# A change to a kernel

A Trainium2 kernel in raw Bass. Each change is traced through the code before it is run; then its result is given, and at the end why.

## The inputs

From the reference program:

~~~python
kernel_name = 'mk_vit_tower_cls_d2_tok_img1024_r4_7c70e9'
~~~

The reference program's inputs, by name, type and shape:

~~~text
x: float32 [32, 3, 96, 96]
cls_tok: float32 [1, 1, 256]
L0_tok_W: float32 [256, 768]
L0_tok_b: float32 [256]
L0_tok_cls_token: float32 [1, 1, 256]
L0_tok_pos_embed: float32 [1, 37, 256]
L0_attn_Wq: float32 [256, 256]
L0_attn_Wk: float32 [256, 256]
L0_attn_Wv: float32 [256, 256]
L0_attn_Wo: float32 [256, 256]
L0_ffn_w_gate: float32 [8, 256]
L0_ffn_w_in: float32 [8, 1024, 256]
L0_ffn_w_out: float32 [8, 256, 1024]
L1_attn_Wq: float32 [256, 256]
L1_attn_bq: float32 [256]
L1_attn_Wk: float32 [256, 256]
L1_attn_bk: float32 [256]
L1_attn_Wv: float32 [128, 256]
L1_attn_bv: float32 [128]
L1_attn_Wqv: float32 [512, 256]
L1_attn_bqv: float32 [512]
L1_attn_Ws: float32 [1, 48]
L1_attn_bs: float32 [1]
L1_attn_Wf: float32 [256, 256]
L1_attn_bf: float32 [256]
L1_attn_Wr1: float32 [512, 256]
L1_attn_br1: float32 [512]
L1_attn_Wr2: float32 [256, 512]
L1_attn_br2: float32 [256]
L1_attn_g1: float32 [256]
L1_attn_b1: float32 [256]
L1_attn_g2: float32 [256]
L1_attn_b2: float32 [256]
L1_ffn_W_fc: float32 [1024, 256]
L1_ffn_ln_w: float32 [1024]
L1_ffn_ln_b: float32 [1024]
L1_ffn_W_proj: float32 [256, 1024]
~~~

## The kernel

This version passes the check below. Parts that the changes do not touch are left out, as marked.

~~~python
from contextlib import ExitStack
import numpy as np
import concourse.bass as bass
from concourse import mybir
F32 = mybir.dt.float32
F32R = mybir.dt.float32r
BF16 = mybir.dt.bfloat16
ALU = mybir.AluOpType
ACT = mybir.ActivationFunctionType
AX = mybir.AxisListType.X
B, IMG, PATCH, CIN = 32, 96, 16, 3
D, H, HD, E, HID = 256, 16, 16, 8, 1024
S = (IMG // PATCH) ** 2 + 2
G = 3
R = G * S
T = -(-B // G)
LAST_SKIP = (G * T - B) * S
P = 128
NP = CIN * PATCH * PATCH // P
DC = D // P
HC = HID // P
RK = 8
QK = 32
HF = H // 2
VW = RK * HD
VE = VW + RK + 1
EPS = 1e-5
LOG_ZERO = -30000.0
MASKED = -1e30
SCALE = HD ** -0.5
CI, CH, CB, CT, CC, CS, CK, CM = np.cumsum([0, P, HF, G, E * E, HD, HD, 4]).tolist()
CW = CM + HF * S
G1, B1, G2, B2, BQ, BK, BR1, LNB, BQV, WSQ = np.cumsum([0, 2, 2, 2, 2, 2, 2, 4, HC, 4]).tolist()
VC = WSQ + 1
TOK, POS, BV, BF, BR2, WSO, BS = np.cumsum([0, D, D, VW, D, D, HD]).tolist()
RW = BS + 1
A_P, A_QKV, A_O, A_END = np.cumsum([0, NP * D, DC * 3 * D, DC * D]).tolist()
W2 = VW + RK + H
C_QK, C_V, C_G, C_F, C_R1, C_R2, C_END = np.cumsum([0, DC * 2 * D, DC * W2, DC * E, DC * D, DC * 2 * D, 4 * D]).tolist()
CHUNK = C_END // E
PV_GROUPS = [(0, 3), (3, 3), (6, 3), (9, 3), (12, 2), (14, 2)]
GS = 12
MS = 11
def constants():
    c = np.zeros((P, CW), np.float32)
    c[:, CI:CI + P] = np.eye(P)
    p = np.arange(P)
    c[:, CH:CH + HF] = p[:, None] // HD == np.arange(HF)
    c[:, CB:CB + G] = np.where(p[:, None] // S == np.arange(G), 0.0, LOG_ZERO)
    c[:, CT:CT + E * E] = (np.arange(E)[None, :] < np.arange(E)[:, None]).astype(np.float32).ravel()
    inv = (np.float32(1.0) / np.float32(10000.0) ** (np.arange(0, HD, 2, dtype=np.float32) / np.float32(HD)))
    ang = (p % S).astype(np.float32)[:, None] * inv.astype(np.float32)[None, :]
    c[:, CC:CC + HD] = np.concatenate([np.cos(ang), np.cos(ang)], 1)
    c[:, CS:CS + HD] = np.concatenate([-np.sin(ang), np.sin(ang)], 1)
    c[:, CK:CK + 4] = p[:, None] // QK == np.arange(4)
    c[:, CM:] = np.tile(np.where(np.arange(S)[None, :] > (p % S)[:, None], MASKED, 0.0), (1, HF))
    return c
def stand(eng, passed):
    eng.sem_inc(passed, 1)
def since(eng, sem, value):
    if not isinstance(value, int) or value > 0:
        eng.wait_ge(sem, value)
def vit_tower(nc, x_tiles, consts, vectors, rows, w_a, w_c, wqv, w_in, w_out, fc, proj, lnw, out):
    with ExitStack() as ctx:
        def sb(name, shape, dt=F32):
            return ctx.enter_context(nc.sbuf_tensor(name, shape, dt))
        def sems(names):
            return [ctx.enter_context(nc.semaphore(n)) for n in names.split()]
        cst = sb("cst", [P, CW])
# ... lines 70 to 73 left out
        wa = sb("wa", [P, 2, A_END], F32R)
        wc = sb("wc", [P, 2, C_END], F32R)
        we_h = sb("we_h", [P, DC, E, D], F32R)
        we_l = sb("we_l", [P, DC, E, D], F32R)
        ebuf = sb("ebuf", [P, 2, HC * D])
# ... lines 79 to 82 left out
        k_exp = sb("k_exp", [P, 2, HF, R])
        q_exp = sb("q_exp", [P, 2, G, R + S])
        sc = sb("sc", [P, H, S])
# ... lines 86 to 94 left out
        x2 = sb("x2", [P, D])
        r2 = sb("r2", [P, D])
        x3 = sb("x3", [P, D])
# ... lines 98 to 100 left out
        cmask = sb("cmask", [P, HF * S], BF16)
        half = sb("half", [P, 1])
        ones = sb("ones", [P, P])
        small = sb("small", [P, 6 * 20])
        smax = sb("smax", [P, H])
        rinv0 = sb("rinv0", [P, H])
        gl = sb("gl", [P, 8, E])
        g8 = sb("g8", [P, 2, E, E])
        qvs = sb("qvs", [P, T, H])
        cb = sb("cb", [P, H])
        vtab = sb("vtab", [P, VW + RK])
# ... lines 112 to 118 stand in the diff
        qk_rows = raw[:, T * D:(T + 2) * D]
        r_rows = raw[:, (T + 2) * D:(T + 4) * D]
        ptf = pt[:].rearrange("p h r -> p (h r)")
        r32 = x_raw[:, 0:4 * R]
        y4 = x_raw[:, 4 * R:6 * R].rearrange("p (c r) -> p c r", c=DC)
        rh = xs[:, 0, 0:4 * R].rearrange("p (j r) -> p j r", j=4)
        rl = xs[:, 1, 0:4 * R].rearrange("p (j r) -> p j r", j=4)
# ... lines 126 to 136 stand in the diff
        score = ctx.enter_context(nc.psum_tensor("score", [P, 2, 512], F32))
        tb = [ctx.enter_context(nc.psum_tensor(f"tb{i}", [P, 512], F32)) for i in range(2)]
        bz = ctx.enter_context(nc.psum_tensor("bz", [P, 512], F32))
        bk2 = lambda i: score[:, i, :]
        cst_in, vec_in, row_in, wp_in, wqkv_in, wo_in, wc_in, wqv_in, x_in, expert_in, fc_in, lnw_in, stored = sems(
            "cst_in vec_in row_in wp_in wqkv_in wo_in wc_in wqv_in x_in expert_in fc_in lnw_in stored")
        init, table, wa_hi, wa_lo, wc_split, x_split, prep, prep_mm = sems(
            "init table wa_hi wa_lo wc_split x_split prep prep_mm")
        patch_mm, embedded, qkv_mm, roped_parts, roped, v0_ready, qkT_mm = sems(
            "patch_mm embedded qkv_mm roped_parts roped v0_ready qkT_mm")
        q_ready, k_ready, s_mm, s_max, shifted, exps, pt_mm, pt_even, pt_odd = sems(
            "q_ready k_ready s_mm s_max shifted exps pt_mm pt_even pt_odd")
        pv0_mm, rinv0_ready, o_ready, wo_mm, res0 = sems("pv0_mm rinv0_ready o_ready wo_mm res0")
        combined, we_hi, we_lo = sems("combined we_hi we_lo")
        gate_mm, gate_step, gate_exp, moe_mm, moe_scaled, moe_acc = sems(
            "gate_mm gate_step gate_exp moe_mm moe_scaled moe_acc")
        qk1_mm, v1_mm, qk1_out, qkT1_mm, v1_ready, v1_moved, pv1_mm, pv1_out, mix_step, mix_exp, x1_kept = sems(
# ... lines 154 to 161 stand in the diff
            return dict(stat=stat, rstd=rstd, normed=normed, at=small[:, at * 20:(at + 1) * 20])
        def turn_place(name):
            mm, hi, lo = sems(f"{name}_mm {name}_hi {name}_lo")
            return dict(mm=mm, hi=hi, lo=lo)
        nA, n1, n2, n3, n4 = (norm_place(f"norm{i}", i) for i in range(5))
        nD = norm_place("normD", 5)
        tA, tO, t1, t2, t3, t4, tD = (turn_place(n) for n in ("xT", "oT", "c1T", "c2T", "attT", "c3T", "dT"))
        aff2, aff4 = sems("aff2 aff4")
        dve_passed, gp_passed = sems("dve_passed gp_passed")
        block = ctx.enter_context(nc.Block())
        @block.sync
        def _(sp):
            sp.dma_start(x_raw[:], x_tiles[0]).then_inc(x_in, 16)
            sp.dma_start(raw[:, A_P:A_QKV], w_a[:, A_P:A_QKV]).then_inc(wp_in, 16)
            sp.dma_start(row[:], rows).then_inc(row_in, 16)
            sp.dma_start(cst[:], consts).then_inc(cst_in, 16)
            sp.dma_start(raw[:, A_QKV:A_O], w_a[:, A_QKV:A_O]).then_inc(wqkv_in, 16)
            sp.dma_start(raw[:, A_O:A_END], w_a[:, A_O:A_END]).then_inc(wo_in, 16)
            sp.dma_start(vec[:], vectors).then_inc(vec_in, 16)
            sp.dma_start(ptf[:, 0:4 * D], wqv).then_inc(wqv_in, 16)
            def load_expert(e):
                sp.dma_start(ebuf[:, 0, :], w_in[e]).then_inc(expert_in, 16)
                sp.dma_start(ebuf[:, 1, :], w_out[e]).then_inc(expert_in, 16)
            def load_x(t):
                sp.wait_ge(x_split, 2 * t)
                sp.dma_start(x_raw[:], x_tiles[t]).then_inc(x_in, 16)
            load_expert(0)
            sp.wait_ge(wa_hi, 3)
            sp.wait_ge(wa_lo, 3)
            sp.dma_start(raw[:], w_c).then_inc(wc_in, 16)
            load_x(1)
            with sp.Fori(1, E) as t:
                load_x(t + 1)
                sp.wait_ge(combined, t)
                load_expert(t)
            load_x(E + 1)
            load_x(E + 2)
# ... lines 199 to 206 stand in the diff
            sp.wait_ge(done, T)
            sp.dma_start(out[B * S - (R - LAST_SKIP):B * S, :], h[LAST_SKIP:R, T - 1, :]).then_inc(stored, 16)
            sp.wait_ge(stored, 16 * T)
        @block.gpsimd
        def _(gp):
            gp.memset(half[:], -0.5).then_inc(init, 1)
            gp.memset(ones[:], 1.0).then_inc(init, 1)
# ... lines 214 to 216 left out
            def split_x(t):
# ... lines 218 to 222 left out
                gp.tensor_tensor(xs[:, 1, :], x_raw[:], xs[:, 0, :].bitcast(F32), ALU.subtract).then_inc(x_split, 1)
            def rstd(n, t, sem=None):
                gp.wait_ge(n["stat"], 3 * t + 3)
                gp.tensor_tensor(n["at"][0:R, 9:10], n["at"][0:R, 8:9], half[0:R], ALU.pow).then_inc(n["rstd"], 1)
            def a_step(t, split=True):
# ... lines 228 to 232 left out
                gp.tensor_tensor(rq[0:R], rc[0:R], rs[0:R], ALU.add).then_inc(roped, 1)
# ... lines 234 to 237 left out
            def a_step_wc(t):
# ... lines 239 to 242 left out
                gp.tensor_tensor(wc[:, 1, part], raw[:, part], wc[:, 0, part].bitcast(F32), ALU.subtract).then_inc(wc_split, 1)
# ... lines 244 to 248 left out
            def c1_add(t, experts):
                for e in experts:
# ... lines 251 to 255 left out
                    gp.tensor_tensor(h[0:R, t, :], h[0:R, t, :], scaled[0:R, e % 4, :], ALU.add).then_inc(moe_acc, 1)
            def c2_keep(t):
                gp.wait_ge(n2["normed"], t + 1)
                stand(gp, gp_passed)
                gp.tensor_tensor(x1b[0:R, t, :], x1[0:R], row[0:R, BF:BF + D], ALU.add).then_inc(x1_kept, 1)
            def c3_h(t):
                gp.wait_ge(n4["normed"], t + 1)
                gp.tensor_tensor(r2[0:R], r2[0:R], row[0:R, BR2:BR2 + D], ALU.add).then_inc(h_r2, 1)
                gp.wait_ge(h_r2, 2 * t + 1)
                stand(gp, gp_passed)
                gp.tensor_tensor(h[0:R, t, :], h[0:R, t, :], r2[0:R], ALU.add).then_inc(h_r2, 1)
# ... lines 267 to 282 left out
                    c1_add(i - 1, range(4, E))
            for i in range(5):
                c_step(i, 0, i)
            with gp.Fori(5, T) as i:
                c_step(i, 0, 4)
            for i in range(T, T + 4):
                c_step(i, i - T + 1, 4)
# ... lines 290 to 296 stand in the diff
            gp.wait_ge(bw_ready, 1)
            def d_step(i, first, last):
                on = [first <= k <= last for k in range(3)]
                if on[0]:
                    rstd(nD, i)
                if on[1]:
                    d2(i - 1)
# ... lines 304 to 309 left out
        def _(act):
            for i, (a, b, s) in enumerate(((A_P, A_QKV, wp_in), (A_QKV, A_O, wqkv_in), (A_O, A_END, wo_in))):
                act.wait_ge(s, 16)
                act.activation(wa[:, 0, a:b], raw[:, a:b], ACT.Copy).then_inc(wa_hi, 1)
            def turn_hi(tp, xh, src, t, free=None):
# ... lines 315 to 317 left out
                act.activation(xh[:], src, ACT.Copy).then_inc(tp["hi"], 1)
            def two(x):
                return x.rearrange("p (c r) -> p c r", c=DC)
            def affine_hi(tp, aff, y, xh, src, g, b, t, free):
                act.wait_ge(tp["mm"], t + 1)
                since(act, tp["lo"], t)
                for c in range(DC):
                    act.activation(y[:, c, :], src[:, c, :], ACT.Identity, bias=vec[:, b + c:b + c + 1],
                                   scale=vec[:, g + c:g + c + 1]).then_inc(aff, 1)
                act.wait_ge(aff, 2 * t + 2)
                since(act, *free)
                act.activation(xh[:], y[:], ACT.Copy).then_inc(tp["hi"], 1)
            def a1_x(t):
                turn_hi(tA, xth[0], two(bk[0][:, 256:256 + 2 * R]), t, (qkv_mm, t))
            def a1_v(t):
                act.wait_ge(qkv_mm, t + 1)
                since(act, pv0_mm, t)
                act.activation(v0[0:R, :, 0:HD], bk[2][0:R, 0:D].rearrange("p (h d) -> p h d", h=H),
                               ACT.Copy).then_inc(v0_ready, 1)
            def a1_q(t):
                act.wait_ge(qkT_mm, t + 1)
                since(act, s_mm, t)
                for f in range(2):
                    act.activation(qd(f),
                                   bk[2][:, f * R:(f + 1) * R].rearrange("p (b s) -> p b s", b=G),
                                   ACT.Copy).then_inc(q_ready, 1)
            def qd(f):
                return q_exp[:, f, :, 0:S]
            def softmax_exp(n):
                act.wait_ge(shifted, 2 * n + 2)
                since(act, pt_mm, 4 * n)
                for b in range(G):
                    act.activation(p_exp[0:R, :, b * S:(b + 1) * S], sc[0:R], ACT.Exp,
                                   bias=cst[0:R, CB + b:CB + b + 1], scale=SCALE).then_inc(exps, 1)
            def pt_out(n, free, groups):
                for g in groups:
# ... lines 354 to 356 left out
                    act.activation(pt[0:R, 4 * g:4 * g + 4, :], tb[g % 2][0:R, 0:4 * R].rearrange("p (h r) -> p h r", h=4),
                                   ACT.Copy).then_inc(pt_odd if g % 2 else pt_even, 1)
            def a2_o(t):
                turn_hi(tO, xth[1], two(bk2(1)[:, 0:2 * R]), t, (wo_mm, t))
            def expert_hi(e):
                act.wait_ge(combined, e + 1)
                act.activation(we_h[:, :, e, :], bz[:].rearrange("p (m n) -> p m n", m=DC), ACT.Copy).then_inc(we_hi, 1)
# ... lines 364 to 391 left out
            def c2_x(t):
                affine_hi(t2, aff2, y2, xth[1], two(tb[0][:, 0:2 * R]), G1, B1, t, (v1_mm, t))
            def c2_rows(t):
                act.wait_ge(qk1_mm, t + 1)
                since(act, qkT1_mm, t)
                act.activation(qk_rows[0:R], tb[1][0:R, :], ACT.Copy).then_inc(qk1_out, 1)
            def c3_rows(t):
                act.wait_ge(wr1_mm, t + 1)
                since(act, r1T_mm, t)
                act.activation(r_rows[0:R], bz[0:R, :], ACT.Copy).then_inc(wr1_out, 1)
            def c2_q(t):
                act.wait_ge(qkT1_mm, t + 1)
                for f in range(2):
                    act.activation(qd(f), tb[0][:, f * R:(f + 1) * R].rearrange("p (b s) -> p b s", b=G),
# ... lines 406 to 411 left out
            def c2_pv(t, groups):
                for g in groups:
# ... lines 414 to 417 left out
                    act.activation(o1[0:R, h0:h0 + k, :],
                                   score[0:R, g % 2, 0:k * VE].rearrange("p (h d) -> p h d", h=k), ACT.Copy).then_inc(pv1_out, 1)
# ... lines 420 to 422 left out
            def c3_att(t):
                turn_hi(t3, xth[2], two(bz[:, 0:2 * R]), t, (wr1_mm, t))
            def c3_x(t):
                affine_hi(t4, aff4, y4, xth[2], two(bz[:, 0:2 * R]), G2, B2, t, (wf_mm, t + 1))
            def c3_relu(t):
                act.wait_ge(r1T_mm, t + 1)
                since(act, relu_lo, t)
                for j in range(4):
                    act.activation(r32[:, j * R:(j + 1) * R], bz[:, j * R:(j + 1) * R], ACT.Relu,
                                   bias=vec[:, BR1 + j:BR1 + j + 1]).then_inc(relu_32, 1)
            def c1_scale(t, pairs):
                for p in pairs:
                    act.wait_ge(moe_mm, 4 * t + p + 1)
                    act.wait_ge(gate_step, GS * t + GS)
                    for e in (2 * p, 2 * p + 1):
                        since(act, moe_acc, E * t + e - 3)
                        act.activation(scaled[0:R, e % 4, :], bk[1 + p % 2][0:R, (e % 2) * D:(e % 2 + 1) * D], ACT.Copy,
                                       scale=gl[0:R, 7, e:e + 1]).then_inc(moe_scaled, 1)
# ... lines 441 to 473 left out
                if on[1]:
                    c1_scale(i - 1, (3,))
                if on[0]:
                    c1_x(i)
            for i in range(5):
                c_step(i, 0, i)
            with act.Fori(5, T) as i:
# ... lines 481 to 493 stand in the diff
                    act.wait_ge(gT_mm, 2 * t + q + 1)
                    if q == 0:
                        since(act, proj_mm, t)
                    act.activation(gth[:, 4 * q:4 * q + 4, :], score[:, q, 0:4 * R].rearrange("p (c r) -> p c r", c=4),
                                   ACT.Copy).then_inc(gT_hi, 1)
            def d_step(i, first, last):
                on = [first <= k <= last for k in range(3)]
# ... lines 501 to 513 left out
        def _(dve):
            V = nc.vector
            def moments(*places):
# ... lines 517 to 519 left out
                for n, src, dst, t, free in places:
                    dve.wait_ge(n["stat"], 3 * t + 1)
                    stand(dve, dve_passed)
                    V.bn_aggr(n["at"][0:R, 6:8], n["at"][0:R, 0:6]).then_inc(n["stat"], 1)
                for n, src, dst, t, free in places:
                    dve.wait_ge(n["stat"], 3 * t + 2)
                    V.tensor_scalar(n["at"][0:R, 8:9], n["at"][0:R, 7:8], EPS, None, ALU.add).then_inc(n["stat"], 1)
            def normed(*places):
                for n, src, dst, t, free in places:
                    dve.wait_ge(n["rstd"], t + 1)
                    since(dve, *free)
                    V.tensor_scalar(dst, src, n["at"][0:R, 6:7], n["at"][0:R, 9:10], ALU.subtract, ALU.mult).then_inc(n["normed"], 1)
# ... lines 532 to 536 left out
            def turn_lo(tp, xh, xl, src, t):
                dve.wait_ge(tp["hi"], t + 1)
                V.tensor_tensor(xl[:], src, xh[:].bitcast(F32), ALU.subtract).then_inc(tp["lo"], 1)
            def affine_lo(tp, y, xh, xl, t):
                dve.wait_ge(tp["hi"], t + 1)
                V.tensor_tensor(xl[:], y[:], xh[:].bitcast(F32), ALU.subtract).then_inc(tp["lo"], 1)
            dve.wait_ge(init, 5)
            dve.wait_ge(row_in, 16)
            V.tensor_tensor(row[0:R, TOK:TOK + D], row[0:R, TOK:TOK + D], row[0:R, POS:POS + D], ALU.add).then_inc(table, 1)
            for i, (a, b) in enumerate(((A_P, A_QKV), (A_QKV, A_O), (A_O, A_END))):
                dve.wait_ge(wa_hi, i + 1)
                V.tensor_tensor(wa[:, 1, a:b], raw[:, a:b], wa[:, 0, a:b].bitcast(F32), ALU.subtract).then_inc(wa_lo, 1)
            dve.wait_ge(cst_in, 16)
            V.tensor_copy(idb[:], ident).then_inc(table, 1)
            V.tensor_copy(cmask[:], cst[:, CM:CW]).then_inc(table, 1)
            def a1_embed(t):
                dve.wait_ge(patch_mm, t + 1)
                V.tensor_tensor(h[0:R, t, :], bk[0][0:R, 0:D], row[0:R, TOK:TOK + D], ALU.add).then_inc(embedded, 1)
                dve.wait_ge(embedded, t + 1)
                norms((nA, h[0:R, t, :], xn[0:R], t, (tA["mm"], t)))
            def a1_x(t):
                turn_lo(tA, xth[0], xtl[0], two(bk[0][:, 256:256 + 2 * R]), t)
            def a1_rope(t):
                dve.wait_ge(qkv_mm, t + 1)
                since(dve, roped, t)
                qk = bk[1][0:R, :].rearrange("p (h d) -> p h d", d=HD)
                cos = cst[0:R, CC:CC + HD].unsqueeze(1).broadcast_to([R, 2 * H, HD])
                V.tensor_tensor(rc[0:R].rearrange("p (h d) -> p h d", d=HD), qk, cos, ALU.mult).then_inc(roped_parts, 1)
                for i in range(2):
                    a, b = i * HD // 2, (1 - i) * HD // 2
                    sin = cst[0:R, CS + a:CS + a + HD // 2].unsqueeze(1).broadcast_to([R, 2 * H, HD // 2])
                    V.tensor_tensor(rs[0:R].rearrange("p (h d) -> p h d", d=HD)[:, :, a:a + HD // 2],
                                    qk[:, :, b:b + HD // 2], sin, ALU.mult).then_inc(roped_parts, 1)
            def a1_k(t):
                dve.wait_ge(qkT_mm, t + 1)
                since(dve, s_mm, t)
                for f in range(2):
                    kT = bk[1][:, f * R:(1 + f) * R].unsqueeze(1).broadcast_to([P, HF, R])
                    V.tensor_tensor(k_exp[:, f], kT, hmask, ALU.mult).then_inc(k_ready, 1)
            def softmax_shift(n):
                dve.wait_ge(s_mm, n + 1)
                s = score[0:R, :, 0:HF * S].rearrange("p f (h j) -> p f h j", j=S)
# ... lines 579 to 581 left out
                for f in range(2):
                    V.tensor_tensor(sc[0:R, f * HF:(f + 1) * HF, :], s[:, f],
                                    smax[0:R, f * HF:(f + 1) * HF].unsqueeze(2).broadcast_to([R, HF, S]),
                                    ALU.subtract).then_inc(shifted, 1)
            def pt_out(n, free):
                for g in (1, 3):
# ... lines 588 to 590 left out
                    V.tensor_copy(pt[0:R, 4 * g:4 * g + 4, :],
                                  tb[1][0:R, 0:4 * R].rearrange("p (h r) -> p h r", h=4)).then_inc(pt_odd, 1)
            def a2_o(t):
                dve.wait_ge(pv0_mm, t + 1)
                o = score[0:R, 0, 0:H * (HD + 1)].rearrange("p (h d) -> p h d", h=H)
# ... lines 596 to 598 left out
                V.tensor_tensor(att[0:R].rearrange("p (h d) -> p h d", h=H), o[:, :, 0:HD],
                                rinv0[0:R].unsqueeze(2).broadcast_to([R, H, HD]), ALU.mult).then_inc(o_ready, 1)
            def a2_lo(t):
                turn_lo(tO, xth[1], xtl[1], two(bk2(1)[:, 0:2 * R]), t)
            def a2_res(t):
                dve.wait_ge(wo_mm, t + 1)
                V.tensor_tensor(h[0:R, t, :], bk2(1)[0:R, 256:512], h[0:R, t, :], ALU.add).then_inc(res0, 1)
            def expert_lo(e):
                dve.wait_ge(we_hi, e + 1)
                V.tensor_tensor(we_l[:, :, e, :], bz[:].rearrange("p (m n) -> p m n", m=DC),
                                we_h[:, :, e, :].bitcast(F32), ALU.subtract).then_inc(we_lo, 1)
# ... lines 610 to 618 left out
            for c in range(DC):
                V.tensor_tensor(tmp[:, c * VW:(c + 1) * VW].rearrange("p (r d) -> p r d", r=RK),
                                wv[:, c, 0:VW].rearrange("p (r d) -> p r d", r=RK), wso.broadcast_to([P, RK, HD]),
                                ALU.mult).then_inc(table, 1)
            V.tensor_tensor(tmp[:, 2 * VW:3 * VW].rearrange("p (r d) -> p r d", r=RK),
                            row[:, BV:BV + VW].rearrange("p (r d) -> p r d", r=RK), wso.broadcast_to([P, RK, HD]),
                            ALU.mult).then_inc(table, 1)
            dve.wait_ge(table, 6)
            V.tensor_reduce(wv[:, :, VW:VW + RK], tmp[:, 0:2 * VW].rearrange("p (c r d) -> p c r d", c=DC, r=RK),
                            AX, ALU.add).then_inc(prep, 1)
            V.tensor_reduce(vtab[:, VW:VW + RK], tmp[:, 2 * VW:3 * VW].rearrange("p (r d) -> p r d", r=RK),
                            AX, ALU.add).then_inc(prep, 1)
            V.tensor_copy(vtab[:, 0:VW], row[:, BV:BV + VW]).then_inc(prep, 1)
            bl = tmp[:, 3 * VW:3 * VW + 4]
            V.tensor_scalar(bl, cst[:, CK:CK + 4], vec[:, WSQ:WSQ + 1], float(QK) ** -0.5, ALU.mult, ALU.mult).then_inc(table, 1)
            dve.wait_ge(table, 7)
            for c in range(4):
                V.tensor_scalar(tmp[:, 3 * VW + 4 + 4 * c:3 * VW + 8 + 4 * c], bl, vec[:, BQV + c:BQV + c + 1], None,
                                ALU.mult).then_inc(table, 1)
            dve.wait_ge(prep_mm, 1)
            V.tensor_copy(wv[:, :, VW + RK:W2], bz[:, 0:2 * H].rearrange("p (c h) -> p c h", c=DC)).then_inc(prep, 1)
            V.tensor_scalar(cb[:], bz[:, 2 * H:3 * H], row[:, BS:BS + 1], None, ALU.add).then_inc(prep, 1)
# ... lines 641 to 668 left out
            def place3(t):
                dve.wait_ge(n2["normed"], t + 1)
                return n3, x1[0:R], x2[0:R], t, (t2["mm"], t)
            def place4(t):
# ... lines 673 to 675 left out
                V.tensor_tensor(r2[0:R], bz[0:R, 256:512], x1b[0:R, t, :], ALU.add).then_inc(r2_ready, 1)
                dve.wait_ge(r2_ready, t + 1)
                return n4, r2[0:R], x3[0:R], t, (t4["mm"], t)
            def c1_x(t):
                turn_lo(t1, xth[0], xtl[0], two(bk[0][:, 0:2 * R]), t)
            def c2_v_move(t):
                dve.wait_ge(v1_ready, 2 * t + 2)
                since(dve, pv1_mm, 6 * t)
                V.tensor_copy(v1[0:R, 0:VE - 1], v1_next[0:R]).then_inc(v1_moved, 1)
            def gate(t, k):
# ... lines 686 to 688 left out
                before = cst[0:R, CT:CT + E * E].rearrange("p (a b) -> p a b", a=E)
# ... lines 690 to 698 left out
                elif k == 2:
                    ins = V.tensor_scalar(g[:, 2, :], g[:, 0, :], g[:, 1, 0:1], None, ALU.subtract)
# ... lines 701 to 704 left out
                elif k == 5:
                    ins = V.tensor_tensor(g8[0:R, 1], g8[0:R, 1], before, ALU.mult)
                elif k == 6:
                    ins = V.tensor_tensor(g8[0:R, 0], g8[0:R, 0], g8[0:R, 1], ALU.add)
                elif k == 7:
                    ins = V.tensor_reduce(g[:, 4, :], g8[0:R, 0], AX, ALU.add)
                elif k == 8:
                    dve.wait_ge(gate_exp, t + 1)
                    ins = V.scalar_tensor_tensor(g[:, 5, :], g[:, 4, :], 1.5, g[:, 3, :], ALU.is_lt, ALU.mult)
                elif k == 9:
                    ins = V.tensor_reduce(g[:, 6, 0:1], g[:, 5, :], AX, ALU.add)
                elif k == 10:
                    ins = V.reciprocal(g[:, 6, 1:2], g[:, 6, 0:1])
                else:
                    ins = V.tensor_scalar(g[:, 7, :], g[:, 5, :], g[:, 6, 1:2], None, ALU.mult)
# ... lines 720 to 722 left out
            def c2_k(t, halves):
                dve.wait_ge(qkT1_mm, t + 1)
                for f in halves:
                    kT = tb[1][:, f * R:(1 + f) * R].unsqueeze(1).broadcast_to([P, HF, R])
                    V.scalar_tensor_tensor(k_exp[:, f], kT, vec[:, BK + f:BK + f + 1], hmask,
                                           ALU.add, ALU.mult).then_inc(k_ready, 1)
            def c2_v(t):
                dve.wait_ge(v1_mm, t + 1)
                since(dve, v1_moved, t)
                V.tensor_tensor(v1_next[0:R], tb[0][0:R, 2 * R:2 * R + VE - 1], vtab[0:R], ALU.add).then_inc(v1_ready, 1)
                V.tensor_tensor(qvs[0:R, t, :], tb[0][0:R, 2 * R + VE - 1:2 * R + W2], cb[0:R], ALU.add).then_inc(v1_ready, 1)
            def mix(t, k):
# ... lines 735 to 740 left out
                rden, top, rsum = (mr[0:R, i] for i in range(3))
# ... lines 742 to 747 left out
                elif k == 1:
                    ins = V.tensor_tensor(c, o1[0:R, :, VW:VW + RK], over(rden), ALU.mult)
                elif k == 2:
                    dve.wait_ge(v1_ready, 2 * t + 2)
                    ins = V.tensor_tensor(c, c, over(qvs[0:R, t, :]), ALU.add)
                elif k == 3:
                    ins = V.tensor_reduce(top, c, AX, ALU.max)
                elif k == 4:
                    ins = V.tensor_tensor(c, c, over(top), ALU.subtract)
                elif k == 5:
                    dve.wait_ge(mix_exp, t + 1)
                    ins = V.tensor_reduce(top, ex, AX, ALU.add)
                elif k == 6:
                    ins = V.reciprocal(rsum, top)
                elif k == 7:
                    ins = V.tensor_tensor(rsum, rsum, rden, ALU.mult)
                elif k == 8:
                    ins = V.tensor_tensor(w, ex, over(rsum), ALU.mult)
                elif k == 9:
                    ins = V.tensor_tensor(o, o, w.unsqueeze(3).broadcast_to([R, H, RK, HD]), ALU.mult)
                else:
# ... lines 769 to 771 left out
                    ins = V.tensor_reduce(att[0:R].rearrange("p (h d) -> p h d", h=H), o.rearrange("p h r d -> p h d r"),
                                          AX, ALU.add)
                ins.then_inc(mix_step, 1)
            def c3_att(t):
                turn_lo(t3, xth[2], xtl[2], two(bz[:, 0:2 * R]), t)
            def c3_x(t):
                affine_lo(t4, y4, xth[2], xtl[2], t)
            def c3_relu(t):
# ... lines 780 to 783 left out
                V.tensor_tensor(rl[:], r32.rearrange("p (j r) -> p j r", j=4), rh[:].bitcast(F32), ALU.subtract).then_inc(relu_lo, 1)
            def c3_res(t):
                dve.wait_ge(wr2_mm, t + 1)
                dve.wait_ge(h_r2, 2 * t + 2)
                V.tensor_tensor(h[0:R, t, :], bz[0:R, 0:D], h[0:R, t, :], ALU.add).then_inc(res1, 1)
# ... lines 789 to 836 left out
            for i in range(2):
                V.tensor_reduce(th[:, i:i + 1], ebuf[:, i, :], AX, ALU.add, apply_absolute_value=True).then_inc(tern, 1)
            dve.wait_ge(tern_mm, 1)
            V.tensor_scalar(th[:, 2:4], tb[0][:, 0:2], 0.5 / (D * HID), 0.5e-6, ALU.mult, ALU.add).then_inc(tern, 1)
            dve.wait_ge(tern, 3)
            V.tensor_scalar(th[:, 4:6], th[:, 2:4], -1.0, None, ALU.mult).then_inc(tern, 1)
            dve.wait_ge(tern, 4)
            dve.wait_ge(wo_mm, T)
            for i in range(2):
                V.tensor_scalar(wa[:, i, 0:HC * D], ebuf[:, i, :], th[:, 4 + i:5 + i], None, ALU.is_lt).then_inc(tern, 1)
            dve.wait_ge(tern, 6)
            for i in range(2):
                V.scalar_tensor_tensor(wa[:, i, 0:HC * D], ebuf[:, i, :], th[:, 2 + i:3 + i],
                                       wa[:, i, 0:HC * D].bitcast(F32), ALU.is_gt, ALU.subtract).then_inc(tern, 1)
# ... lines 851 to 858 left out
                norms((nD, h[0:R, t, :], xn[0:R], t, (tD["mm"], t) if not isinstance(t, int) or t else (t1["mm"], T)))
            def d1_x(t):
                turn_lo(tD, xth[0], xtl[0], two(bk[0][:, 0:2 * R]), t)
            def d2_norm(t):
                st = mx[0:R, 0, 0:12]
                for q in range(2):
                    dve.wait_ge(gelu, 2 * t + q + 1)
# ... lines 866 to 876 stand in the diff
                    V.tensor_tensor(gtl[:, 4 * q:4 * q + 4, :], score[:, q, 0:4 * R].rearrange("p (c r) -> p c r", c=4),
# ... lines 878 to 892 stand in the diff
                    d2_lo(i - 2)
                if on[0]:
                    d1_norm(i)
                if on[1]:
                    d2_norm(i - 1)
                if on[2]:
                    d2_out(i - 2)
# ... lines 900 to 908 left out
        def _(pe):
            def mm3(dst, lh, ll, rh_, rl_, first, last):
                pe.matmul(dst, lh, rh_, start=first, stop=False)
                pe.matmul(dst, lh, rl_, start=False, stop=False)
                return pe.matmul(dst, ll, rh_, start=False, stop=last)
            def product(dst, xh, xl, w, at, width, cols):
                a, b = cols
                for c in range(DC):
                    o = at + c * width
                    last = mm3(dst, xh[:, c, :], xl[:, c, :], w[:, 0, o + a:o + b], w[:, 1, o + a:o + b], c == 0, c == DC - 1)
                return last
            def turned(dst, x):
                for c in range(DC):
                    last = pe.transpose(dst[:, c * R:(c + 1) * R], x[0:R, c * P:(c + 1) * P], cst[0:R, CI:CI + R])
# ... lines 923 to 926 left out
            def a1_patch(t):
                pe.wait_ge(x_split, 2 * t + 2)
                since(pe, tA["lo"], t)
                for c in range(NP):
                    last = mm3(bk[0][0:R, 0:D], xs[:, 0, c * R:(c + 1) * R], xs[:, 1, c * R:(c + 1) * R],
                               wa[:, 0, A_P + c * D:A_P + (c + 1) * D], wa[:, 1, A_P + c * D:A_P + (c + 1) * D],
# ... lines 933 to 936 left out
            def a1_qkv(t):
# ... lines 938 to 940 left out
                product(bk[1][0:R, :], xth[0], xtl[0], wa, A_QKV, 3 * D, (0, 2 * D))
                product(bk[2][0:R, 0:D], xth[0], xtl[0], wa, A_QKV, 3 * D, (2 * D, 3 * D)).then_inc(qkv_mm, 1)
# ... lines 943 to 947 left out
            def scores(n, causal):
                pe.wait_ge(q_ready, 2 * n + 2)
                pe.wait_ge(k_ready, 2 * n + 2)
                for f in range(2):
                    dst = score[0:R, f, 0:HF * S]
                    if causal:
                        pe.matmul(dst, idb[0:R, 0:R], cmask[0:R], start=True, stop=False)
                    for b in range(G):
                        last = pe.matmul(dst, q_exp[:, f].rearrange("p b x -> p (b x)")[:, b * R:(b + 1) * R],
                                         k_exp[:, f, :, b * S:(b + 1) * S], start=(not causal and b == 0), stop=(b == G - 1))
                last.then_inc(s_mm, 1)
            def turn_p(n):
                pe.wait_ge(exps, 3 * n + 3)
                for g in range(4):
# ... lines 962 to 965 left out
                    for i in range(4):
                        last = pe.transpose(tb[g % 2][0:R, i * R:(i + 1) * R], p_exp[0:R, 4 * g + i, :], cst[0:R, CI:CI + R])
                    last.then_inc(pt_mm, 1)
            def a2_pv(t):
# ... lines 970 to 972 left out
                for i in range(H):
                    last = pe.matmul(score[0:R, 0, i * (HD + 1):(i + 1) * (HD + 1)], pt[0:R, i, :], v0[0:R, i, :],
# ... lines 975 to 978 left out
            def a2_wo(t):
                pe.wait_ge(tO["lo"], t + 1)
                product(bk2(1)[0:R, 256:512], xth[1], xtl[1], wa, A_O, D, (0, D)).then_inc(wo_mm, 1)
            def combine(e, m):
# ... lines 983 to 985 left out
                for c in range(HC):
                    last = pe.matmul(bz[:, m * D:(m + 1) * D], ebuf[:, 0, c * D + m * P:c * D + (m + 1) * P],
                                     ebuf[:, 1, c * D:(c + 1) * D], start=(c == 0), stop=(c == HC - 1))
# ... lines 989 to 992 left out
            pe.wait_ge(table, 3)
# ... lines 994 to 999 left out
            pe.wait_ge(table, 11)
            tmp = p_exp[:].rearrange("p h r -> p (h r)")
            for c in range(4):
                for m in range(DC):
                    pe.matmul(bz[:, m * H + 4 * c:m * H + 4 * c + 4], ptf[:, c * D + m * P:c * D + (m + 1) * P],
                              tmp[:, 3 * VW:3 * VW + 4], start=True, stop=True)
                last = pe.matmul(bz[:, 2 * H + 4 * c:2 * H + 4 * c + 4], ones[:],
# ... lines 1007 to 1038 left out
            def c1_moe(t, pairs):
                for p in pairs:
                    since(pe, moe_scaled, E * t + 2 * (p - 1))
                    for c in range(DC):
                        last = mm3(bk[1 + p % 2][0:R, :], xth[0][:, c, :], xtl[0][:, c, :],
                                   we_h[:, c, 2 * p:2 * p + 2, :].rearrange("p e d -> p (e d)"),
                                   we_l[:, c, 2 * p:2 * p + 2, :].rearrange("p e d -> p (e d)"), c == 0, c == DC - 1)
                    last.then_inc(moe_mm, 1)
            def c2_x(t):
                since(pe, pt_even, 2 * (t + T))
                since(pe, pt_odd, 2 * (t + T))
                turn(t2, tb[0][:, 0:2 * R], x2, n3["normed"], t)
            def c2_qkv(t):
                pe.wait_ge(t2["lo"], t + 1)
                product(tb[1][0:R, :], xth[1], xtl[1], wc, C_QK, 2 * D, (0, 2 * D)).then_inc(qk1_mm, 1)
                product(tb[0][0:R, 2 * R:2 * R + W2], xth[1], xtl[1], wc, C_V, W2, (0, W2)).then_inc(v1_mm, 1)
            def c2_qkT(t):
                pe.wait_ge(qk1_out, t + 1)
                pe.wait_ge(v1_ready, 2 * t + 2)
                turned(tb[0][:, 0:2 * R], qk_rows[:, 0:D])
                turned(tb[1][:, 0:2 * R], qk_rows[:, D:2 * D]).then_inc(qkT1_mm, 1)
            def c2_pv(t, groups):
# ... lines 1061 to 1063 left out
                for g in groups:
# ... lines 1065 to 1067 left out
                    for i in range(k):
                        last = pe.matmul(score[0:R, g % 2, i * VE:(i + 1) * VE], pt[0:R, h0 + i, :], v1[0:R, :],
                                         start=True, stop=True)
                    last.then_inc(pv1_mm, 1)
            def c3_att(t):
                since(pe, res1, t)
                pe.wait_ge(mix_step, MS * t + MS)
                turned(bz[:, 0:2 * R], att).then_inc(t3["mm"], 1)
            def c3_wf(t):
                pe.wait_ge(t3["lo"], t + 1)
                product(bz[0:R, 256:512], xth[2], xtl[2], wc, C_F, D, (0, D)).then_inc(wf_mm, 1)
            def c3_x(t):
                turn(t4, bz[:, 0:2 * R], x3, n4["normed"], t)
            def c3_r1(t):
                pe.wait_ge(t4["lo"], t + 1)
                product(bz[0:R, :], xth[2], xtl[2], wc, C_R1, 2 * D, (0, 2 * D)).then_inc(wr1_mm, 1)
            def c3_r1T(t):
                pe.wait_ge(wr1_out, t + 1)
                turned(bz[:, 0:2 * R], r_rows[:, 0:D])
                turned(bz[:, 2 * R:4 * R], r_rows[:, D:2 * D]).then_inc(r1T_mm, 1)
            def c3_r2(t):
                pe.wait_ge(relu_lo, t + 1)
                for j in range(4):
                    o = C_R2 + j * D
                    last = mm3(bz[0:R, 0:D], rh[:, j, :], rl[:, j, :], wc[:, 0, o:o + D], wc[:, 1, o:o + D], j == 0, j == 3)
# ... lines 1093 to 1137 left out
            pe.wait_ge(tern, 2)
            pe.wait_ge(pt_even, 2 * T)
            pe.matmul(tb[0][:, 0:2], ones[:], th[:, 0:2], start=True, stop=True).then_inc(tern_mm, 1)
            pe.wait_ge(tern, 3)
            for i in range(1, 5):
                c_step(i, 0, i)
            with pe.Fori(5, T) as i:
                c_step(i, 0, 4)
            for i in range(T, T + 4):
                c_step(i, i - T + 1, 4)
            pe.wait_ge(tern, 9)
# ... lines 1149 to 1154 stand in the diff
                pe.wait_ge(tD["lo"], t + 1)
                since(pe, gelu, 2 * t)
                for q in range(2):
                    for c in range(DC):
                        w = fct[:, c, q * 512:(q + 1) * 512]
                        pe.matmul(bk[1 + q][0:R, :], xth[0][:, c, :], w, start=(c == 0), stop=False)
# ... lines 1161 to 1179 stand in the diff
                if on[2]:
                    d2_turn(i - 2)
                if on[1]:
                    d1_fc(i - 1)
                if on[2]:
                    d2_proj(i - 2)
                if on[0]:
# ... lines 1187 to 1193 left out
def lay_out(i):
    f = np.float32
    a = {k: np.asarray(v) for k, v in i.items()}
# ... lines 1197 to 1202 left out
    xt = np.zeros((T, P, NP, G, S), f)
# ... lines 1204 to 1206 left out
    rows = np.zeros((P, RW), f)
    tok = np.concatenate([a["cls_tok"].reshape(1, D), a["L0_tok_cls_token"].reshape(1, D),
                          np.broadcast_to(a["L0_tok_b"], (S - 2, D))], 0)
    pos = np.concatenate([np.zeros((1, D), f), a["L0_tok_pos_embed"].reshape(S - 1, D)], 0)
    rows[:R, TOK:TOK + D] = np.tile(tok, (G, 1))
    rows[:R, POS:POS + D] = np.tile(pos, (G, 1))
# ... lines 1213 to 1215 left out
    vectors = np.concatenate(
        [column(a["L1_attn_g1"], 2), column(a["L1_attn_b1"], 2), column(a["L1_attn_g2"], 2), column(a["L1_attn_b2"], 2),
         column(a["L1_attn_bq"], 2), column(a["L1_attn_bk"], 2), column(a["L1_attn_br1"], 4), column(a["L1_ffn_ln_b"], HC),
         column(a["L1_attn_bqv"], 4), np.tile(ws[:QK], 4)[:, None]], 1)
    w_a = np.concatenate(
        [chunks(a["L0_tok_W"].T, NP), chunks(np.concatenate([a["L0_attn_Wq"].T, a["L0_attn_Wk"].T, a["L0_attn_Wv"].T], 1), DC),
         chunks(a["L0_attn_Wo"].T, DC)], 1)
    wv = np.concatenate([a["L1_attn_Wv"].T, np.zeros((D, W2 - VW), f)], 1)
    w_c = np.concatenate(
        [chunks(np.concatenate([a["L1_attn_Wq"].T, a["L1_attn_Wk"].T], 1), DC), chunks(wv, DC), chunks(a["L0_ffn_w_gate"].T, DC),
         chunks(a["L1_attn_Wf"].T, DC), chunks(a["L1_attn_Wr1"].T, DC), chunks(a["L1_attn_Wr2"].T, 4)], 1)
    return {
        "x_tiles": xt.reshape(T, P, NP * R), "consts": constants(), "vectors": vectors, "rows": rows,
        "w_a": w_a, "w_c": w_c, "wqv": chunks(a["L1_attn_Wqv"], 4),
        "w_in": a["L0_ffn_w_in"].reshape(E, P, HC * D), "w_out": a["L0_ffn_w_out"].transpose(0, 2, 1).reshape(E, P, HC * D),
        "fc": chunks(a["L1_ffn_W_fc"].T, DC), "proj": chunks(a["L1_ffn_W_proj"].T, HC),
        "lnw": np.broadcast_to(a["L1_ffn_ln_w"], (R, HID)),
    }
def kernel(**inputs):
# ... lines 1235 to 1237 left out
    arrays = {f"in_{k}": np.ascontiguousarray(v) for k, v in lay_out(inputs).items()}
    args = [nc.dram_tensor(k, v.shape, mybir.dt.from_np(v.dtype), kind="ExternalInput").ap() for k, v in arrays.items()]
    out = nc.dram_tensor("out_0", (B * S, D), F32, kind="ExternalOutput").ap()
    vit_tower(nc, *args, out)
    r = run(nc, [arrays], core_ids=[0])
    return r.results[0]["out_0"].reshape(B, S, D)
~~~

## The check

Each version is built for the chip and then run in the instruction-level simulator with its race detector on. The run must end, and the outputs must be finite and agree with the reference within bounds. A version can fail by a data race, a semaphore race, a deadlock, NaN or inf, wrong values, a read of memory that it has not written, or a refusal by the build. The simulator fills memory that was never written with NaN and refuses most reads of bytes that still belong to an earlier tile. The race detector takes semaphore waits and drains, with what follows from them, as order. Queue order serves between TensorE's matmuls and transposes, except in the row-tile case below; on another engine it does not order a compute instruction's write after an earlier compute instruction's read, whatever the distance. It also counts as data races, when nothing orders them, two engines on one PSUM bank and 32-partition quadrant, reads included; two matmuls from different row tiles of one tiling mode into one bank and quadrant; and two Pool instructions in which different Q7 cores both read or both write the same 16 partitions, the cores being counted from each operand's start partition. A wait on an engine's compute instruction covers its earlier compute instructions. Most reads of SBUF or PSUM bytes last written under another tensor's name are refused, padding included.

## Change 1, to the kernel above

~~~diff
--- before.py
+++ after.py
@@ -112,7 +112,7 @@
         mx = sb("mx", [P, 3, H * RK])
         mr = sb("mr", [P, 3, H])
         th = sb("th", [P, 6])
-        grs = sb("grs", [P, T, 2])
+        lnw_r = sb("lnw_r", [P, HC], F32R)
         o1f = o1[:].rearrange("p h d -> p (h d)")
         rc, rs, rq = (o1f[:, i * 2 * D:(i + 1) * 2 * D] for i in range(3))
         x1b = raw[:, 0:T * D].rearrange("p (t d) -> p t d", t=T)
@@ -126,11 +126,16 @@
         fct = wa[:, 0, 0:DC * HID].rearrange("p (c n) -> p c n", c=DC)
         projt = wa[:, 1, 0:HC * D].rearrange("p (c n) -> p c n", c=HC)
         gel = ebuf[:, 0, 0:HID]
-        gw = ebuf[:, 1, 0:HID]
-        bw = ebuf[:, 0, HID:HID + D]
+        lnwc, lnwc_l = (vtab[:, i * HC:(i + 1) * HC] for i in range(2))
+        lnwc_h = lnw_r[:]
+        pw_h = ([wa[:, 0, HC * D + c * D:HC * D + (c + 1) * D] for c in range(6)]
+                + [wa[:, 1, HC * D + c * D:HC * D + (c + 1) * D] for c in range(2)])
+        pw_l = we_h[:, 1].rearrange("p e d -> p (e d)").rearrange("p (c n) -> p c n", c=HC)
+        bw = x2
+        ncs = x3
         gth = we_h[:, 0].rearrange("p e d -> p (e d)")[:, 0:HC * R].rearrange("p (c r) -> p c r", c=HC)
-        gtl = we_h[:, 1].rearrange("p e d -> p (e d)")[:, 0:HC * R].rearrange("p (c r) -> p c r", c=HC)
-        lnwt = k_exp[:].rearrange("p f h r -> p (f h r)")[:, 0:HID]
+        gtl = we_h[:, 0].rearrange("p e d -> p (e d)")[:, HC * R:2 * HC * R].rearrange("p (c r) -> p c r", c=HC)
+        gst = qvs
         ident = cst[:, CI:CI + P]
         hmask = cst[:, CH:CH + HF].unsqueeze(2).broadcast_to([P, HF, R])
         bk = [ctx.enter_context(nc.psum_tensor(f"bank{i}", [P, 512], F32)) for i in range(3)]
@@ -154,8 +159,8 @@
             "qk1_mm v1_mm qk1_out qkT1_mm v1_ready v1_moved pv1_mm pv1_out mix_step mix_exp x1_kept")
         wf_mm, r2_ready, h_r2, wr1_mm, wr1_out, r1T_mm, relu_hi, relu_32, relu_lo, wr2_mm, res1 = sems(
             "wf_mm r2_ready h_r2 wr1_mm wr1_out r1T_mm relu_hi relu_32 relu_lo wr2_mm res1")
-        tern, tern_mm, fc_mm, gelu, g_stat, g_rstd, gw_ready, gT_mm, gT_hi, gT_lo, bw_ready = sems(
-            "tern tern_mm fc_mm gelu g_stat g_rstd gw_ready gT_mm gT_hi gT_lo bw_ready")
+        tern, tern_mm, fc_mm, gelu, g_stat, g_rstd, gT_mm, gT_hi, gT_lo, bw_ready, lnw_split, pw_ready, centred = sems(
+            "tern tern_mm fc_mm gelu g_stat g_rstd gT_mm gT_hi gT_lo bw_ready lnw_split pw_ready centred")
         proj_mm, hb_ready, done = sems("proj_mm hb_ready done")
         def norm_place(name, at):
             stat, rstd, normed = sems(f"{name}_stat {name}_rstd {name}_normed")
@@ -199,8 +204,8 @@
             sp.wait_ge(combined, E)
             sp.dma_start(ebuf[:, 0, :], fc).then_inc(fc_in, 16)
             sp.dma_start(ebuf[:, 1, :], proj).then_inc(fc_in, 16)
-            sp.wait_ge(s_mm, 2 * T)
-            sp.dma_start(lnwt[0:R], lnw).then_inc(lnw_in, 16)
+            sp.wait_ge(v1_ready, 2 * T)
+            sp.dma_start(lnwc, lnw[0:1, :].rearrange("o (c p) -> p (o c)", p=P), allow_slow_non_contiguous=True).then_inc(lnw_in, 16)
             with sp.Fori(0, T - 1) as t:
                 sp.wait_ge(done, t + 1)
                 sp.dma_start(out[bass.ds(t * R, R), :], h[0:R, t, :]).then_inc(stored, 16)
@@ -290,7 +295,7 @@
             def d2(t):
                 gp.wait_ge(g_stat, 4 * t + 4)
                 stand(gp, gp_passed)
-                gp.tensor_tensor(grs[0:R, t, 1:2], grs[0:R, t, 0:1], half[0:R], ALU.pow).then_inc(g_rstd, 1)
+                gp.tensor_tensor(gst[0:R, t, 3:4], gst[0:R, t, 2:3], half[0:R], ALU.pow).then_inc(g_rstd, 1)
                 gp.wait_ge(nD["normed"], t + 1)
                 stand(gp, gp_passed)
                 gp.tensor_tensor(h[0:R, t, :], h[0:R, t, :], bw[0:R], ALU.add).then_inc(hb_ready, 1)
@@ -481,13 +486,20 @@
                 c_step(i, 0, 4)
             for i in range(T, T + 4):
                 c_step(i, i - T + 1, 4)
+            act.wait_ge(lnw_in, 16)
+            act.activation(lnwc_h, lnwc, ACT.Copy).then_inc(lnw_split, 1)
+            act.wait_ge(lnw_split, 2)
+            for c in range(HC):
+                act.activation(pw_h[c], projt[:, c, :].bitcast(F32), ACT.Copy, scale=lnwc_h[:, c:c + 1].bitcast(F32)).then_inc(pw_ready, 1)
+                act.activation(pw_l[:, c, :], projt[:, c, :].bitcast(F32), ACT.Copy, scale=lnwc_l[:, c:c + 1]).then_inc(pw_ready, 1)
             def d1(t):
                 turn_hi(tD, xth[0], two(bk[0][:, 0:2 * R]), t, (fc_mm, 2 * t))
             def d1_gelu(t):
                 for q in range(2):
                     act.wait_ge(fc_mm, 2 * t + q + 1)
                     if q == 0:
-                        since(act, gw_ready, t)
+                        since(act, gT_mm, 2 * t)
+                        since(act, g_stat, 4 * t)
                     act.activation(gel[0:R, q * 512:(q + 1) * 512], bk[1 + q][0:R, :], ACT.Gelu).then_inc(gelu, 1)
             def d2_hi(t):
                 for q in range(2):
@@ -866,11 +878,9 @@
                     V.bn_stats(st[:, 6 * q:6 * q + 6], gel[0:R, q * 512:(q + 1) * 512]).then_inc(g_stat, 1)
                 dve.wait_ge(g_stat, 4 * t + 2)
                 stand(dve, dve_passed)
-                V.bn_aggr(mr[0:R, 0, 0:2], st).then_inc(g_stat, 1)
+                V.bn_aggr(gst[0:R, t, 0:2], st).then_inc(g_stat, 1)
                 dve.wait_ge(g_stat, 4 * t + 3)
-                V.tensor_scalar(grs[0:R, t, 0:1], mr[0:R, 0, 1:2], EPS, None, ALU.add).then_inc(g_stat, 1)
-                since(dve, gT_mm, 2 * t)
-                V.scalar_tensor_tensor(gw[0:R], gel[0:R], mr[0:R, 0, 0:1], lnwt[0:R], ALU.subtract, ALU.mult).then_inc(gw_ready, 1)
+                V.tensor_scalar(gst[0:R, t, 2:3], gst[0:R, t, 1:2], EPS, None, ALU.add).then_inc(g_stat, 1)
             def d2_lo(t):
                 for q in range(2):
                     dve.wait_ge(gT_hi, 2 * t + q + 1)
@@ -878,15 +888,21 @@
                                     gth[:, 4 * q:4 * q + 4, :].bitcast(F32), ALU.subtract).then_inc(gT_lo, 1)
             def d2_out(t):
                 dve.wait_ge(proj_mm, t + 1)
+                V.scalar_tensor_tensor(r2[0:R], ncs[0:R], gst[0:R, t, 0:1], tb[0][0:R, 0:D], ALU.mult, ALU.add).then_inc(centred, 1)
+                dve.wait_ge(centred, t + 1)
                 dve.wait_ge(hb_ready, t + 1)
                 dve.wait_ge(g_rstd, t + 1)
-                V.scalar_tensor_tensor(h[0:R, t, :], tb[0][0:R, 0:D], grs[0:R, t, 1:2], h[0:R, t, :],
+                V.scalar_tensor_tensor(h[0:R, t, :], r2[0:R], gst[0:R, t, 3:4], h[0:R, t, :],
                                        ALU.mult, ALU.add).then_inc(done, 1)
+            dve.wait_ge(lnw_split, 1)
+            V.tensor_tensor(lnwc_l, lnwc, lnwc_h.bitcast(F32), ALU.subtract).then_inc(lnw_split, 1)
             dve.wait_ge(pv1_mm, 6 * T)
             V.tensor_copy(pt[:, 0:HC, :], vec[:, LNB:LNB + HC].unsqueeze(2).broadcast_to([P, HC, R])).then_inc(tern, 1)
             dve.wait_ge(tern_mm, 2)
             V.tensor_copy(bw[0:R], tb[1][0:R, 0:D]).then_inc(bw_ready, 1)
-            dve.wait_ge(lnw_in, 16)
+            dve.wait_ge(tern_mm, 3)
+            V.tensor_scalar(ncs[0:R], tb[1][0:R, D:2 * D], -1.0, None, ALU.mult).then_inc(bw_ready, 1)
+            dve.wait_ge(bw_ready, 2)
             def d_step(i, first, last):
                 on = [first <= k <= last for k in range(3)]
                 if on[2]:
@@ -1149,6 +1165,11 @@
             for c in range(HC):
                 last = pe.matmul(tb[1][0:R, 0:D], pt[:, c, :], projt[:, c, :].bitcast(F32), start=(c == 0), stop=(c == HC - 1))
             last.then_inc(tern_mm, 1)
+            pe.wait_ge(pw_ready, 2 * HC)
+            for c in range(HC):
+                pe.matmul(tb[1][0:R, D:2 * D], ones[:, 0:R], pw_h[c].bitcast(F32), start=(c == 0), stop=False)
+                last = pe.matmul(tb[1][0:R, D:2 * D], ones[:, 0:R], pw_l[:, c, :].bitcast(F32), start=False, stop=(c == HC - 1))
+            last.then_inc(tern_mm, 1)
             def d1_x(t):
                 turn(tD, bk[0][:, 0:2 * R], xn, nD["normed"], t)
             def d1_fc(t):
@@ -1161,19 +1182,18 @@
                         last = pe.matmul(bk[1 + q][0:R, :], xtl[0][:, c, :], w, start=False, stop=(c == DC - 1))
                     last.then_inc(fc_mm, 1)
             def d2_turn(t):
-                pe.wait_ge(gw_ready, t + 1)
+                pe.wait_ge(gelu, 2 * t + 2)
                 since(pe, gT_lo, 2 * t)
                 for q in range(2):
                     for c in range(4):
                         k = 4 * q + c
-                        last = pe.transpose(score[:, q, c * R:(c + 1) * R], gw[0:R, k * P:(k + 1) * P], cst[0:R, CI:CI + R])
+                        last = pe.transpose(score[:, q, c * R:(c + 1) * R], gel[0:R, k * P:(k + 1) * P], cst[0:R, CI:CI + R])
                     last.then_inc(gT_mm, 1)
             def d2_proj(t):
                 pe.wait_ge(gT_lo, 2 * t + 2)
                 since(pe, done, t)
                 for c in range(HC):
-                    pe.matmul(tb[0][0:R, 0:D], gth[:, c, :], projt[:, c, :], start=(c == 0), stop=False)
-                    last = pe.matmul(tb[0][0:R, 0:D], gtl[:, c, :], projt[:, c, :], start=False, stop=(c == HC - 1))
+                    last = mm3(tb[0][0:R, 0:D], gth[:, c, :], gtl[:, c, :], pw_h[c], pw_l[:, c, :], c == 0, c == HC - 1)
                 last.then_inc(proj_mm, 1)
             def d_step(i, first, last):
                 on = [first <= k <= last for k in range(3)]
~~~

### Trace

1. Hunks in order.
 - Allocation: `grs` [P,T,2] goes; `lnw_r` [P,8] F32R comes.
 - Aliases: `lnwc`, `lnwc_l` lie in `vtab`; `pw_h` in `wa`; `pw_l` in `we_h[:, 1]`; `bw` is x2; `ncs` is x3; `gtl` moves to `we_h[:, 0]`; `gst` is `qvs`. `gw` and `lnwt` go.
 - Semaphores: `gw_ready` goes; `lnw_split`, `pw_ready` and `centred` come.
 - sync: the `lnw` load goes to `vtab` as [128,8], behind `v1_ready`.
 - gpsimd: the pow works in `gst` columns 2 and 3.
 - scalar: splits the weight, makes 16 scaled blocks, and `d1_gelu` has new waits.
 - vector: statistics in `gst`, no `gw` product, a two-step `d2_out`, `lnwc_l`, `ncs`.
 - tensor: a third `tern_mm` group in `tb[1]` columns 256:512; `d2_turn` reads `gel`; `d2_proj` uses `mm3`.

2. Do the slices fit? D=256, HC=8, A_END = 1536+1536+512 = 3584. `pw_h` for c=0..5 is plane 0, columns 2048 to 3584, ending exactly at A_END; c=6,7 is plane 1, 2048 to 2560. `fct` and `projt` hold 0:2048 and do not overlap it. `pw_l` is 8*256 = 2048 = E*D. R = 3*38 = 114, so `gth` is 0:912 and `gtl` 912:1824, under 2048. `vtab` is 136 wide and 16 are used. `qvs` has 16 columns per tile and 4 are used. SBUF shrinks by 88-32 bytes. All fit.

3. Is `vtab` free when the DMA lands? Its last reader is `c2_v(T-1)`, the first of two increments that bring `v1_ready` to 2T = 22. sync waits `sp.wait_ge(v1_ready, 2 * T)`, so the read is finished. The source view has 128 partitions by 8 elements, matching `lnwc`. ACT waits `lnw_in` 16 before reading.

4. `lnw_split`: ACT raises it to 1; DVE waits 1, writes `lnwc_l`, raises it to 2; ACT waits 2. The two increments are strictly chained. DVE's read of `lnwc` follows lnw_in through ACT. No semaphore race.

5. Are the bytes under `pw_h` still wanted as QKV and Wo weights? DVE executed `dve.wait_ge(wo_mm, T)` before its `tern` writes, and those precede its second `lnw_split` increment. ACT's wait for 2 therefore covers the last `a2_wo` and the earlier PE reads, and also the ternary `projt` it reads. For `pw_l`, `c1_scale(T-1, (3,))` waited `moe_mm` 4T, so PE has finished with `we_h`. Closed.

6. Does `pw_ready` count right? Two increments for each of 8 blocks give 16; PE waits `2 * HC` = 16, all from ACT. Its matmul bitcasts both sides to F32, so operand types agree.

7. `tb[1]` is now used by two consecutive PE groups. PE writes `tb[1][0:R, 0:D]`, raises `tern_mm` to 2, then runs `pe.wait_ge(pw_ready, 2 * HC)` and writes `tb[1][0:R, D:2 * D]`. DVE runs `dve.wait_ge(tern_mm, 2)` and then `V.tensor_copy(bw[0:R], tb[1][0:R, 0:D])`. Columns differ, but a row of 512 fp32 is one 2 KiB bank, and partitions 0:114 share all four quadrants. Does anything put the DVE read before the PE write?

8. Backward from the PE write: `pw_ready` 16 comes from ACT's last block; ACT's last foreign wait is `act.wait_ge(lnw_split, 2)`; that increment is DVE's `lnwc_l` instruction, which stands before `dve.wait_ge(pv1_mm, 6 * T)`, the `pt` copy and the `bw` copy. PE's only other wait nearby is `pe.wait_ge(tern, 9)`, raised by the `pt` copy, also before the `bw` copy. `bw_ready` 1 is raised by that copy, but the printed preamble of PE and ACT never waits on it. So the DVE read has only a lower bound, `tern_mm` 2, and the PE write has no edge from it. The Trainium skill's PSUM page says such accesses collide by bank × quadrant, whichever columns they touch, and the check counts them as a race. If ACT finishes its 16 blocks early, the overlap is also real in time; if not, the order remains accidental.

9. Is `ncs` sound in itself? DVE waits `tern_mm` 3 and negates the column sum. `ones` transposed times the block repeats the sum on 114 rows. DVE then waits `bw_ready` 2. x2 and x3 were last read by PE in its c steps, before `tern_mm` 2. Sound.

10. GELU reuse, t=1: ACT waits `gT_mm` 2 and `g_stat` 4. Turn 0 gives gT_mm 2; tile 0 gives 2+1+1 = 4 on `g_stat`. At t=5 the numbers are 10 and 20, at t=10 they are 20 and 40. Both readers of `gel` are covered, and so is the `bn_aggr` read of `st` before the next `bn_stats`. In PE's step i, `d2_turn(i-2)` precedes `d1_fc(i-1)`, so gelu i-1 does not wait on anything behind itself there. ACT's step order is left out; nothing printed shows a cycle.

11. `d2_out`: is r2 overwritten early? Its reader at t-1 raises `done`; `d2_proj(t)` waits `done` t before `proj_mm`, which DVE awaits. `centred` t+1 guards the read after the write. The older Pool read of r2 ended before `h_r2` 2T, which `c3_res` awaited.

12. Values: rstd*(gelu·PW - mean*colsum) plus the old bias term equals the normalised product. `projt` is ternary, so `pw_h` repeats `lnwc_h` exactly and `pw_l` carries the rest. No value fault is seen.

13. Ranking: the one fault found is the missing edge between DVE's `bw` read and PE's third group in bank `tb[1]`. It holds on every schedule for a detector that goes by semaphore order, and comes before any output. The forecast is a data race through a PSUM bank conflict.

Verdict before the run: it fails with a data race (chance of passing: 5 in 100).

### Result

The version failed with a data race.

~~~text
PsumBankConflict: PSUM bank conflict (core 0): DVE READ(tb1) and the earlier PE WRITE(tb1) both use PSUM bank 6, partitions 0-31, and nothing orders them: the earlier instruction is PE instruction #2403 and engine DVE is only synchronized with PE instructions through #2393.
Prior Instruction I-4622 :  PE Matmult out=[dt.float32@tb1_set+256:[[512, 114], [1, 256]]] in=[dt.float32@we_h_set+3072:[[4096, 128], [1, 256]], dt.float32@ones_set:[[128, 128], [1, 114]]] start_tensor_calc=False stop_tensor_calc=False tile_size=(128, 128) tile_position=(0, 0) 
Current Instruction I-2775 : DVE TensorCopy wait:S[tern_mm]>=2 out=[dt.float32@x2_set:[[256, 114], [1, 256]]] in=[dt.float32@tb1_set:[[512, 114], [1, 256]]]  update:S[bw_ready]++1
~~~

## Trying a fix

Steps 7, 8 and 13 already found this: DVE's `bw` copy waits only for `tern_mm` 2, hence PE #2393. PE #2403, the c=4 `pw_l` matmul into `tb1_set+256`, shares bank 6. PE must wait for `bw_ready` 1 before its third group.

~~~diff
--- before.py
+++ after.py
@@ -1167,4 +1167,5 @@
             last.then_inc(tern_mm, 1)
             pe.wait_ge(pw_ready, 2 * HC)
+            pe.wait_ge(bw_ready, 1)
             for c in range(HC):
                 pe.matmul(tb[1][0:R, D:2 * D], ones[:, 0:R], pw_h[c].bitcast(F32), start=(c == 0), stop=False)
~~~

The copy's own increment now precedes every write of the third group. No cycle arises: the copy needs only `tern_mm` 2, raised before PE waits. The second `bw_ready` increment follows `tern_mm` 3, so it comes after the waited-for first one. No space or total changes. The remaining risk is a second fault hidden in the D steps, in left-out lines or in the numbers; the printed reuse waits recount cleanly. Chance of passing: 88 in 100.

The patched version passed the check.

The pass confirms that the wait on `bw_ready` 1 closes the conflict and that all the rest of the change, which the try left as it was, runs to the end in the simulator; the patched version was not run on a chip. The patch cures the fault. It gives up only the freedom of PE to start its third group while DVE still copies `bw`. By the printed lines it is not the only place to mend: if DVE waited for `tern_mm` 3 before the `bw` copy, the read would follow the third group, whose own waits do not need that copy, and `start=True` there clears bits of the bank but not the data in the other columns. That form was not run.

## Why change 1 failed

The deciding rule comes from the message, the stated check and the Trainium skill's PSUM page: two engines on one bank and quadrant need an order, whatever columns they touch. Before the change, no PE write to `tb[1]` is printed after the bias group, so the `bw` copy needed only its lower bound, `tern_mm` 2.

A chip is exposed too: by the PSUM page, overlap raises `PSUM_COLLISION` (status 1004) and corrupts the read. That timing was not run on one.

The trace in hindsight. The forecast was right. Steps 7 and 8 decided it, and they hold. A false phrase stands in step 5: "its second `lnw_split` increment". DVE makes only one, which is the semaphore's second; the order drawn from it stands. Step 6 is also wrong that the matmul "bitcasts both sides to F32": only `pw_h[c]` and `pw_l[:, c, :]` are bitcast, and `ones` is F32 already, so the types still agree. These counts recompute: 16 for `pw_ready`, 9 for `tern`, 22 for `v1_ready`, 4 for `g_stat` per tile. Step 10 left ACT's step order open because its lines are left out. The patched version keeps the weight split, the buffer reuse, the `gst` layout and the `centred` step unchanged, and its pass settles them for the simulator.

To carry over. When a change adds a matmul group to the free columns of a PSUM bank whose earlier result another engine still reads, trace the waits before the new write and before that read, and see that one of the two is ordered after the other wherever they share a quadrant; disjoint columns give no protection.
